# A change to a kernel

A Trainium2 kernel in raw Bass. Each change is traced through the code before it is run; then its result is given, and at the end why.

## The inputs

From the reference program:

~~~python
kernel_name = 'mk_gnn_ffn_d1_gnn_r8_90c850'
~~~

The reference program's inputs, by name, type and shape:

~~~text
x: float32 [1250, 768]
src: int32 [40000]
dst: int32 [40000]
L0_gnn_W1: float32 [768, 768]
L0_gnn_att_src1: float32 [768]
L0_gnn_att_dst1: float32 [768]
L0_gnn_b1: float32 [768]
L0_gnn_W2: float32 [768, 768]
L0_gnn_att_src2: float32 [768]
L0_gnn_att_dst2: float32 [768]
L0_gnn_b2: float32 [768]
L0_ffn_Wqk: float32 [768, 1536]
L0_ffn_bqk: float32 [1536]
L0_ffn_Wv: float32 [3, 768, 256]
L0_ffn_bv: float32 [3, 256]
L0_ffn_conv_w: float32 [256, 1, 3]
L0_ffn_conv_b: float32 [256]
L0_ffn_glob: float32 [4, 256]
L0_ffn_pos_bias: float32 [64, 64]
L0_ffn_Wg1: float32 [768, 32]
L0_ffn_bg1: float32 [32]
L0_ffn_Wg2: float32 [32, 3]
L0_ffn_bg2: float32 [3]
L0_ffn_Wp: float32 [768, 768]
L0_ffn_bp: float32 [768]
~~~

## The kernel

This version passes the check below. Parts that the changes do not touch are left out, as marked.

~~~python
import numpy as np
import concourse.bass as bass
from concourse import mybir
from contextlib import ExitStack
F32 = mybir.dt.float32
F32R = mybir.dt.float32r
BF16 = mybir.dt.bfloat16
FP16 = mybir.dt.float16
I32 = mybir.dt.int32
U16 = mybir.dt.uint16
BYTES = {F32: 4, F32R: 4, I32: 4, BF16: 2, FP16: 2, U16: 2}
ALU = mybir.AluOpType
ACT = mybir.ActivationFunctionType
AX = mybir.AxisListType
N = 1250
E = 40000
D = 768
# ... lines 18 to 20 left out
T = 125
NT = N // T
P = 128
KC = D // P
HALF = D // 2
HC = HD // P
G = 80
GE = E // G
ET = GE // T
W = 20
WP = (N + W - 1) // W
CTW = N + W
ACT_COLUMNS = 9
SHARES = 6
PER_TILE = G // NT
# ... lines 36 to 41 stand in the diff
NEG_SLOPE = 0.2
FAR = -1e30
ROUND = 12582912.0
WB = HD
WG = WB + GATE
BLOCKS = 3 * HEADS
SPAN = ((0, 418), (418, 416), (834, 416))
BANK = 512
SCALE = HD ** -0.5
TURNED_PARTS = (slice(0, 4), slice(4, NT))
Y_LOADS = (range(0, 1), range(1, 3), range(3, 8), range(8, 9), range(9, 10))
PARTS = ((1, 0), (0, 1), (0, 0))
HIGH_FIRST = ((0, 0), (0, 1), (1, 0))
class Own:
    def __init__(self, eng, sem):
        self.eng, self.sem, self.base, self.n = eng, sem, 0, 0
    def mark(self, ins):
        ins.then_inc(self.sem, 1)
        self.n += 1
    def wait(self):
        self.eng.wait_ge(self.sem, self.base + self.n)
# ... lines 63 to 73 left out
def program(nc, x, src, dst, gnn, ffn, out):
    ctx = ExitStack()
    with ctx:
        def sem(name):
            return ctx.enter_context(nc.semaphore(name))
# ... lines 79 to 88 left out
        ident = sb("ident", [P, P], F32, 0)
        ones = sb("ones", [P, P], F32, after("ident"))
        gate_scale = sb("gate_scale", [T, HEADS, NT], F32, after("ones"))
        asd = sb("asd", [T, NT, 2], F32, after("gate_scale"))
        ad_slope = sb("ad_slope", [T, NT], F32, after("asd"))
# ... lines 94 to 99 left out
        counts = sb("counts", [T, NT, N], U16, after("H_lo"))
        Wg = [sb("W_hi", [P, KC, WX], F32R, after("counts")), None]
# ... lines 102 to 104 left out
        Wraw = sb("Wraw", [P, KC, WX], F32, tensors["counts"][0])
# ... lines 106 to 143 left out
        ct_f = sb("ct_f", [T, 2, NT, T], F32, tensors["W_hi"][0])
        Wraw2 = sb("Wraw2", [P, KC, WX], F32, tensors["xall"][0])
        attb2 = sb("attb2", [P, 2, D], F32, after("Wraw2"))
        product = sb("product", [P, 2, D], F32, after("attb2"))
        h_next = sb("h_next", [T, NT, D], F32, tensors["xall"][0])
        asb = sb("asb", [T, NT, T], F32, max(after("xall"), after("product")))
        prob = sb("prob", [T, N], F32, after("asb"))
# ... lines 151 to 164 left out
        assert after("half2") <= tensors["asb"][0]
# ... lines 166 to 199 left out
        assert after("pexp") <= tensors["w_raw"][0] and after("w_raw") <= tensors["asb"][0]
# ... lines 201 to 209 left out
        PS = ctx.enter_context(nc.psum_tensor("PS", [P, 8, 512], F32))
        def blocks(bank, n):
            return PS[:, bank:bank + (n + 3) // 4, :].rearrange("p b (q c) -> p (b q) c", c=P)[:, 0:n, :]
        def bank(b, rows, cols):
            return PS[0:rows, b, 0:cols]
        edges_in, bases_in, x_in, w_in, att_in = (sem(s) for s in
            ("edges_in", "bases_in", "x_in", "w_in", "att_in"))
        dve_counts = sem("dve_counts")
        pool_own, dve_own, act_own = sem("pool_own"), sem("dve_own"), sem("act_own")
        consts_ready = sem("consts_ready")
        edge_rows_ready, edge_rows_turned, tables_ready = sem("edge_rows_ready"), sem("edge_rows_turned"), sem("tables_ready")
        x_head_in, stats_ready, sums_ready, means_ready, squares_ready, rstd_ready = (sem(s) for s in
            ("x_head_in", "stats_ready", "sums_ready", "means_ready", "squares_ready", "rstd_ready"))
        att_cols_ready = sem("att_cols_ready")
        w_hi_ready, w_lo_ready, att_hi_ready = sem("w_hi_ready"), sem("w_lo_ready"), sem("att_hi_ready")
        xn_ready, xn_turned, xt_raw_ready, xt_hi_ready, xt_lo_ready = (sem(s) for s in
            ("xn_ready", "xn_turned", "xt_raw_ready", "xt_hi_ready", "xt_lo_ready"))
        h_free = sem("h_free")
        h_done, h_hi_ready, h_lo_ready = (sem(s) for s in
            ("h_done", "h_hi_ready", "h_lo_ready"))
        onehots_ready, group_counted, window_free = (sem(s) for s in
            ("onehots_ready", "group_counted", "window_free"))
# ... lines 232 to 238 stand in the diff
        half_ready, x_again, x_plus_ready, x2_stored, var_ready, ln_ready, xn2_ready = (sem(s) for s in
            ("half_ready", "x_again", "x_plus_ready", "x2_stored", "var_ready", "ln_ready", "xn2_ready"))
        LAYER = [{name: sem(f"{name}_{l}") for name in (
            "bias_in", "slope_ready", "asb_turned", "asb_ready", "line_ready", "arg_ready", "exp_ready",
            "probs_ready", "probs_turned", "pt_hi", "pt_lo", "rows_done", "rows_out", "rows_turned",
            "xt_hi", "xt_lo", "msgs_done", "msgs_out")} for l in range(2)]
        ws_in, ws_hi, ws_lo, tabs_in, tri_ready = (sem(s) for s in ("ws_in", "ws_hi", "ws_lo", "tabs_in", "tri_ready"))
        group_done, group_hi, group_free, conv_ready, conv_hi = (sem(s) for s in
            ("group_done", "group_hi", "group_free", "conv_ready", "conv_hi"))
        scores_done, max_ready, pexp_ready, pexp_turned, pexp_hi, pexp_lo = (sem(s) for s in
            ("scores_done", "max_ready", "pexp_ready", "pexp_turned", "pexp_hi", "pexp_lo"))
        gate_arg, gate_exp, gate_ready = (sem(s) for s in ("gate_arg", "gate_exp", "gate_ready"))
        ys_stored = [sem("ys_stored_even"), sem("ys_stored_odd")]
        y_loaded = [sem(f"y_loaded_{n}") for n in range(len(Y_LOADS))]
        x2_loaded = [sem("x2_loaded"), sem("x2_last_loaded")]
        out_stored = [sem("out_stored_even"), sem("out_stored_odd")]
        bp_in, y_scaled, y_turned, yt_hi, yt_lo, x2_plus, proj_done, out_ready = (sem(s) for s in
            ("bp_in", "y_scaled", "y_turned", "yt_hi", "yt_lo", "x2_plus", "proj_done", "out_ready"))
        y_dram = nc.dram_tensor("y_scratch", [N, D], F32).ap()
        x2_dram = nc.dram_tensor("x2_scratch", [N, D], F32).ap()
        block = ctx.enter_context(nc.Block())
        def rows_in(eng, to, frm, s):
            eng.dma_start(to[0:120], frm[0:120]).then_inc(s, 16)
            eng.dma_start(to[120:T], frm[120:T]).then_inc(s, 16)
        def rows_out_to(eng, to, frm, s):
            eng.dma_start(to[0:120], frm[0:120, :]).then_inc(s, 16)
            eng.dma_start(to[120:T], frm[120:T, :]).then_inc(s, 16)
        def act_terms(l):
            L = LAYER[l]
# ... lines 268 to 274 stand in the diff
            act_slope_line(l, 0)
        def act_slope_line(l, d):
            L = LAYER[l]
            nc.scalar.activation(prob[:, :], asb[:, :, :].rearrange("p a b -> p (a b)"), ACT.Identity,
                                 bias=ad_slope[:, bass.ds(d, 1)], scale=NEG_SLOPE).then_inc(L["line_ready"], 1)
        def act_exp_edges(l, d):
            L = LAYER[l]
            nc.scalar.wait_ge(L["arg_ready"], d + 1)
            nc.scalar.activation(prob[:, :], prob[:, :], ACT.Exp).then_inc(L["exp_ready"], 1)
        def act_line(l, d):
            nc.scalar.wait_ge(LAYER[l]["probs_turned"], 2 * d)
            act_slope_line(l, d)
            act_exp_edges(l, d)
        def act_probs_high(l, d):
            L = LAYER[l]
            for h, part in enumerate(TURNED_PARTS):
                nc.scalar.wait_ge(L["probs_turned"], 2 * d + 1 + h)
                nc.scalar.activation(PT[0][:, part, :], blocks(0, NT)[0:T, part, 0:T], ACT.Copy).then_inc(L["pt_hi"], 1)
        def act_rows_high(l, d):
            L = LAYER[l]
            if l == 0:
                nc.scalar.wait_ge(L["rows_turned"], d + 1)
                nc.scalar.activation(XT[0][:, :, :], blocks(0, KC)[:, :, 0:T], ACT.Relu).then_inc(L["xt_hi"], 1)
            else:
                nc.scalar.wait_ge(L["rows_turned"], d + 1)
                nc.scalar.activation(xnT[0][:, :, bass.ds(d * T, T)], blocks(row_bank(l, d), KC)[:, :, 0:T], ACT.Copy).then_inc(L["xt_hi"], 1)
        def act_normalise(d):
            nc.scalar.wait_ge(ln_ready, d + 1)
            nc.scalar.activation(xn2[:, :], rows[:, :], ACT.Identity, bias=ln2[:, 3:4], scale=ln2[:, 2:3]).then_inc(xn2_ready, 1)
        def act_messages_next(l, d):
            L = LAYER[l]
# ... lines 306 to 332 stand in the diff
                act_rows_high(l, 0)
                with act.Fori(1, NT - 2) as d:
                    act_probs_high(l, d + 1)
                    act_line(l, d + 2)
                    act_messages_next(l, d - 1)
                    act_rows_high(l, d)
                act_probs_high(l, NT - 1)
                for d in (NT - 2, NT - 1):
                    act_messages_next(l, d - 1)
                    act_rows_high(l, d)
                act.wait_ge(L["rows_done"], 2 * NT)
# ... lines 344 to 350 stand in the diff
                with act.Fori(1, NT - 2) as d:
                    act_probs_high(l, d + 1)
                    act_line(l, d + 2)
                    act_rows_high(l, d - 1)
                    act_normalise(d)
                act_probs_high(l, NT - 1)
                for d in (NT - 2, NT - 1):
                    act_rows_high(l, d - 1)
                    act_normalise(d)
        def counts_of(d):
            return counts[:, bass.ds(d, 1), :].rearrange("p a b -> p (a b)")
        def dve_args(l, d, own):
            L, dve, cnt = LAYER[l], nc.vector, counts_of(d)
            ad = asd[:, bass.ds(d, 1), 1:2].rearrange("p a b -> p (a b)")
            src = asb[:, :, :].rearrange("p a b -> p (a b)")
            own.done(dve.tensor_scalar(far[:, :], cnt, 0.0, FAR, ALU.is_equal, ALU.mult))
            if isinstance(d, int) and d == 0:
                dve.wait_ge(L["asb_ready"], 1)
            own.mark(dve.memset(stat[:, 5:6], 0.0))
            own.done(dve.tensor_tensor_reduce(out=junk[:, :], in0=src, in1=far[:, :], scale=1.0, scalar=-3e38, op0=ALU.add, op1=ALU.max, accum_out=stat[:, 0:1]))
# ... lines 371 to 375 left out
        def dve_numerators(l, d, own):
            L, dve = LAYER[l], nc.vector
            dve.wait_ge(L["exp_ready"], d + 1)
            dve.scalar_tensor_tensor(prob[:, :], prob[:, :], 1.0, counts_of(d), ALU.mult, ALU.mult, accum_out=stat[:, 3:4]).then_inc(L["probs_ready"], 1)
            dve.wait_ge(L["probs_ready"], d + 1)
            own.done(dve.reciprocal(rden[:, bass.ds(d, 1)], stat[:, 3:4]))
# ... lines 382 to 387 left out
        def dve_probs_low(l, d):
            L, dve = LAYER[l], nc.vector
            dve.wait_ge(L["pt_hi"], 2 * d + 2)
            dve.tensor_tensor(PT[1][:, :, :], blocks(0, NT)[0:T, :, 0:T], PT[0][:, :, :].bitcast(F32), ALU.subtract).then_inc(L["pt_lo"], 1)
        def dve_rows_out(l, d):
            L, dve = LAYER[l], nc.vector
# ... lines 394 to 399 left out
            for h in range(2):
                part = slice(h * HALF, (h + 1) * HALF)
                dve.wait_ge(L["rows_done"], 2 * d + 1 + h)
                dve.scalar_tensor_tensor(rows[:, part], bank(3 + h, T, HALF), rden[:, bass.ds(d, 1)], other[:, part], ALU.mult, ALU.add).then_inc(L["rows_out"], 1)
        def dve_row_stats(d, own):
            dve = nc.vector
            dve.wait_ge(LAYER[1]["rows_out"], 2 * d + 2)
            for h in range(2):
                last = dve.bn_stats(bn2[:, h, :], rows[:, h * HALF:(h + 1) * HALF])
# ... lines 409 to 413 left out
        STAT_STEPS = 3
        def dve_rows_low(l, d):
            L, dve = LAYER[l], nc.vector
            dve.wait_ge(L["xt_hi"], d + 1)
            src = blocks(row_bank(l, d), KC)[:, :, 0:T]
            if l == 0:
                dve.scalar_tensor_tensor(XT[1][:, :, :], src, 0.0, XT[0][:, :, :].bitcast(F32), ALU.max, ALU.subtract).then_inc(L["xt_lo"], 1)
            else:
                at = bass.ds(d * T, T)
                dve.tensor_tensor(xnT[1][:, :, at], src, xnT[0][:, :, at].bitcast(F32), ALU.subtract).then_inc(L["xt_lo"], 1)
        def dve_slope(l):
            nc.vector.tensor_scalar(ad_slope[:, :], asd[:, :, 1], NEG_SLOPE, None, ALU.mult).then_inc(LAYER[l]["slope_ready"], 1)
# ... lines 426 to 432 stand in the diff
            dve_probs(l, 1, own)
            dve.wait_ge(L["bias_in"], 16)
            if l == 0:
                dve_rows_out(l, 0)
                dve_probs_low(l, 1)
                dve_probs(l, 2, own)
                dve_rows_low(l, 0)
                with dve.Fori(1, NT - 2) as d:
                    kept = own.enter(d - 1, PROB_STEPS)
                    dve_rows_out(l, d)
                    dve_probs_low(l, d + 1)
                    dve_probs(l, d + 2, own)
# ... lines 445 to 458 left out
                    dve_probs_low(l, d + 1)
                    dve_probs(l, d + 2, own, stats_of=d)
                    dve_rows_low(l, d - 1)
                    own.leave(kept, NT - 3)
                dve_rows_out(l, NT - 2)
                dve_probs_low(l, NT - 1)
                dve_row_stats(NT - 2, own)
                dve_rows_low(l, NT - 3)
                dve_rows_out(l, NT - 1)
                dve_row_stats(NT - 1, own)
                dve_rows_low(l, NT - 2)
        def row_bank(l, d):
# ... lines 471 to 482 stand in the diff
                if isinstance(d, int) and d == 0:
                    pe.wait_ge(L["asb_ready"], 1)
                if l == 0 and (not isinstance(d, int) or d >= 2):
                    pe.wait_ge(L["xt_lo"], d - 1)
                for s in range(NT):
                    last = pe.transpose(blocks(0, NT)[0:T, s, 0:T], prob[:, s * T:(s + 1) * T], ident[0:T, 0:T])
                    if s + 1 in (TURNED_PARTS[0].stop, NT):
                        last.then_inc(L["probs_turned"], 1)
            def mix(d):
                pe.wait_ge(L["pt_hi"], 2 * d + 1)
                for h in range(2):
                    if not isinstance(d, int) or d >= 1:
                        pe.wait_ge(L["rows_out"], 2 * d - 1 + h)
                    for n in range(3 * NT):
# ... lines 497 to 501 left out
                        last = pe.matmul(bank(3 + h, T, HALF), PT[a][:, s, :], H[b][:, s, h * HALF:(h + 1) * HALF], start=(n == 0), stop=(n == 3 * NT - 1))
                    last.then_inc(L["rows_done"], 1)
            def turn_out(d, n):
# ... lines 505 to 512 left out
                for k in range(KC):
                    last = pe.transpose(blocks(row_bank(l, d), KC)[:, k, 0:T], src[:, k * P:(k + 1) * P], ident[0:T, 0:T])
                last.then_inc(L["rows_turned"], 1)
            def next_messages(d):
                if l == 1:
                    return
                pe.wait_ge(w2_lo, 1)
                pe.wait_ge(L["xt_hi"], d + 1)
                pe.wait_ge(L["msgs_out"], d + 1)
                for h, (lo, hi) in enumerate(((0, HALF), (HALF, WX))):
                    for n in range(3 * KC):
                        if (h, n) == (0, 2 * KC):
                            pe.wait_ge(L["xt_lo"], d + 1)
                        (a, b), k = HIGH_FIRST[n // KC], n % KC
# ... lines 527 to 533 stand in the diff
            turn_probs(1)
            if l == 0:
                turn_out(0, 2)
                with pe.Fori(1, NT - 1) as d:
                    mix(d)
                    turn_probs(d + 1)
                    next_messages(d - 1)
                    turn_out(d, d + 2)
                mix(NT - 1)
                next_messages(NT - 2)
                turn_out(NT - 1, NT)
                next_messages(NT - 1)
            else:
# ... lines 547 to 583 left out
        def pe_columns(kind, e, groups=range(HC * 3)):
            slot = "qk".index(kind)
            nc.tensor.wait_ge(ws_lo, 3 * e + slot + 1)
            for n in groups:
                b = pe_group((kind, e, n))
                c, start, size = column_group(n)
                for m in range(3 * KC):
                    (x_, y_), k = PARTS[m // KC], m % KC
                    last = nc.tensor.matmul(bank(b, P, size), Ws[x_][slot][:, k, c * P:(c + 1) * P], xnT[y_][:, k, start:start + size],
                                            start=(m == 0), stop=(m == 3 * KC - 1))
                last.then_inc(group_done, 1)
        def pe_values(e, i):
# ... lines 596 to 598 left out
            for m in range(3 * KC):
                (x_, y_), k = PARTS[m // KC], m % KC
                last = nc.tensor.matmul(bank(b, T, width), xnT[x_][:, k, i * T:(i + 1) * T], Ws[y_][2][:, k, 0:width], start=(m == 0), stop=(m == 3 * KC - 1))
            last.then_inc(group_done, 1)
        def pe_scores(e, i):
# ... lines 604 to 608 left out
            for j in range(0, width, BANK):
                size = min(BANK, width - j)
                for m in range(3 * HC):
                    (x_, y_), c = PARTS[m // HC], m % HC
                    last = nc.tensor.matmul(bank(j // BANK, T, size), qT[x_][:, c, i * T:(i + 1) * T], kT[y_][:, c, j:j + size], start=(m == 0), stop=(m == 3 * HC - 1))
            last.then_inc(scores_done, 1)
        def pe_turn(e, i):
# ... lines 616 to 619 left out
            for s in range(i + 1):
                last = nc.tensor.transpose(blocks(3, NT)[0:T, s, 0:T], pexp[0:T, s * T:(s + 1) * T], ident[0:T, 0:T])
            last.then_inc(pexp_turned, 1)
        def pe_weighted(e, i):
# ... lines 624 to 626 left out
            for m in range(3 * (i + 1)):
                (x_, y_), s = PARTS[m // (i + 1)], m % (i + 1)
                last = nc.tensor.matmul(bank(b, T, HD), pT[x_][:, s, :], vs[y_][:, s, :], start=(m == 0), stop=(m == 3 * (i + 1) - 1))
            last.then_inc(group_done, 1)
        def turn_last(i):
# ... lines 632 to 634 left out
            for k in range(KC):
                last = nc.tensor.transpose(blocks(2 * (i % 2), KC)[:, k, 0:T], y_in[:, i, k * P:(k + 1) * P], ident[0:T, 0:T])
            last.then_inc(y_turned, 1)
        def pe_ffn(pe):
            pe_columns("q", 0, range(HC, 2 * HC))
            pe.wait_ge(LAYER[1]["xt_lo"], NT)
# ... lines 641 to 655 left out
        def act_weight(b):
# ... lines 657 to 661 left out
            nc.scalar.activation(Ws[0][b % 3][:, :, 0:width], w_raw[:, :, 0:width], ACT.Copy).then_inc(ws_hi, 1)
        def act_column_group(kind, e, n):
            to = (qT if kind == "q" else kT)[0]
# ... lines 665 to 667 left out
            nc.scalar.activation(to[:, c, start:start + size], bank(6 + u % 2, P, size), ACT.Identity, bias=bias_col(kind, e, c)).then_inc(group_hi, 1)
# ... lines 669 to 671 left out
        def act_conv_high(c):
            nc.scalar.wait_ge(conv_ready, c + 1)
            nc.scalar.activation(qT[0][:, c, :], pexp[:, :], ACT.Copy).then_inc(conv_hi, 1)
# ... lines 675 to 677 left out
        def act_values(e, i):
            u = USE["v", e, i]
            nc.scalar.wait_ge(group_done, u + 1)
            nc.scalar.activation(vs[0][:, i, :], bank(6 + u % 2, T, HD), ACT.Copy).then_inc(group_hi, 1)
        def act_exp(e, i):
            nc.scalar.wait_ge(max_ready, e * NT + i + 1)
            r = i % 2
            nc.scalar.activation(pexp[0:T, 0:seen(i)], PS[0:T, 0:3, :].rearrange("p b c -> p (b c)")[:, 0:seen(i)], ACT.Exp,
                                 bias=att_max[:, 2 + r:3 + r], scale=SCALE, accum_out=att_den[:, r:r + 1]).then_inc(pexp_ready, 1)
        def act_turned(e, i):
            nc.scalar.wait_ge(pexp_turned, e * NT + i + 1)
            nc.scalar.activation(pT[0][:, 0:i + 1, :], blocks(3, NT)[0:T, 0:i + 1, 0:T], ACT.Copy).then_inc(pexp_hi, 1)
        def scale(i):
            batch = [i in b for b in Y_LOADS].index(True)
            nc.scalar.wait_ge(y_loaded[batch], 32)
            for e in range(HEADS):
                part = y_in[:, i, e * HD:(e + 1) * HD]
                last = nc.scalar.activation(part, part, ACT.Copy, scale=gate_scale[:, e, i:i + 1])
            last.then_inc(y_scaled, 1)
        def last_high(i):
# ... lines 698 to 700 left out
            nc.scalar.activation(yT[0][:, i % 2, :, :], blocks(2 * (i % 2), KC)[:, :, 0:T], ACT.Copy).then_inc(yt_hi, 1)
# ... lines 702 to 729 left out
        def dve_column_group(kind, e, n):
            to = qT if kind == "q" else kT
# ... lines 732 to 734 left out
            nc.vector.scalar_tensor_tensor(to[1][:, c, start:start + size], bank(6 + u % 2, P, size), bias_col(kind, e, c),
                                           to[0][:, c, start:start + size].bitcast(F32), ALU.add, ALU.subtract).then_inc(group_free, 1)
# ... lines 737 to 739 left out
        def dve_first_queries(own):
# ... lines 741 to 743 left out
            def queries(groups):
                for n in groups:
# ... lines 746 to 748 left out
                    dve.tensor_scalar(q_raw[:, c, 1 + start:1 + start + size], bank(6 + u % 2, P, size), bias_col("q", 0, c), None, ALU.add).then_inc(group_free, 1)
# ... lines 750 to 790 left out
        def dve_values(e, i):
            u = USE["v", e, i]
            nc.vector.wait_ge(group_hi, HIGH["v", e, i] + 1)
            if e == 0:
                nc.vector.tensor_tensor(gate_h[:, i, :], PS[0:T, 6 + u % 2, HD:WG], bg1_b[:, :], ALU.add)
            nc.vector.tensor_tensor(vs[1][:, i, :], bank(6 + u % 2, T, HD), vs[0][:, i, :].bitcast(F32), ALU.subtract).then_inc(group_free, 1)
        def dve_max(e, i, own):
            dve, r = nc.vector, i % 2
            s = PS[0:T, 0:3, :].rearrange("p b c -> p (b c)")
# ... lines 800 to 803 left out
        def dve_turned(e, i):
            nc.vector.wait_ge(pexp_hi, e * NT + i + 1)
            nc.vector.tensor_tensor(pT[1][:, 0:i + 1, :], blocks(3, NT)[0:T, 0:i + 1, 0:T], pT[0][:, 0:i + 1, :].bitcast(F32), ALU.subtract).then_inc(pexp_lo, 1)
        def dve_weighted(e, i, own):
# ... lines 808 to 812 left out
            dve.scalar_tensor_tensor(ys_out[:, m % 2, :], bank(6 + u % 2, T, HD), att_den[:, 2 + r:3 + r],
                                     bv_b[:, e * HD:(e + 1) * HD], ALU.mult, ALU.add).then_inc(group_free, 1)
        def gate_less_max(own):
# ... lines 816 to 818 left out
            dve.tensor_tensor(gate_e[:, :, :], gate_e[:, :, :], gate_c[:, 0:1, :].to_broadcast([T, HEADS, NT]), ALU.subtract).then_inc(gate_arg, 1)
        def gate_over_sum(to, own):
# ... lines 821 to 824 left out
            return dve.tensor_tensor(to[:, :, :], gate_e[:, :, :], gate_c[:, 0:1, :].to_broadcast([T, HEADS, NT]), ALU.mult)
        def gate_logits(own):
# ... lines 827 to 829 left out
            for e in range(HEADS):
                own.done(dve.tensor_tensor(gate_t[:, :, :], gate_h[:, :, :], wg2_b[:, :, e:e + 1].rearrange("p a b -> p b a").to_broadcast([T, NT, GATE]), ALU.mult))
# ... lines 832 to 854 left out
        def turned_low(i):
            nc.vector.wait_ge(yt_hi, i + 1)
            nc.vector.tensor_tensor(yT[1][:, i % 2, :, :], blocks(2 * (i % 2), KC)[:, :, 0:T], yT[0][:, i % 2, :, :].bitcast(F32), ALU.subtract).then_inc(yt_lo, 1)
# ... lines 858 to 880 left out
        def pool_ffn(pool):
            pool.wait_ge(LAYER[1]["probs_ready"], NT)
# ... lines 883 to 893 left out
        def sp_ffn(sp):
            L = LAYER[1]
            sp.wait_ge(L["probs_ready"], NT)
            with nc.allow_non_contiguous_dma(reason="small tables, a column for each chunk"):
# ... lines 898 to 900 left out
            for to, frm in ((bg1_b, ffn["bg1"]), (bg2_b, ffn["bg2"])):
                sp.dma_start(to[:, :], frm.rearrange("(o n) -> o n", o=1).to_broadcast([T, frm.shape[0]])).then_inc(tabs_in, 16)
            sp.dma_start(wg2_b[:, :, :].rearrange("p a b -> p (a b)"), ffn["Wg2"].rearrange("(o a) b -> o (a b)", o=1).to_broadcast([T, GATE * HEADS])).then_inc(tabs_in, 16)
            sp.dma_start(bv_b[:, :], ffn["bv"].rearrange("(o a) b -> o (a b)", o=1).to_broadcast([T, D])).then_inc(tabs_in, 16)
        @block.sync
        def _(sp):
# ... lines 907 to 916 left out
            for c in range(KC):
                sp.dma_start(Wraw2[:, c, 0:D], gnn[1]["W"][c * P:(c + 1) * P, :]).then_inc(w2_in, 16)
            for a, name in enumerate(("as", "ad")):
                sp.dma_start(attb2[:, a, :], gnn[1][name].rearrange("(o n) -> o n", o=1).to_broadcast([P, D])).then_inc(att2_in, 16)
            sp.wait_ge(counts_ready, NT)
            sp.dma_start(bias_b[:, :], gnn[0]["b"].rearrange("(o n) -> o n", o=1).to_broadcast([T, D])).then_inc(LAYER[0]["bias_in"], 16)
            sp.wait_ge(LAYER[0]["rows_out"], 2 * NT)
            sp.dma_start(bias_b[:, :], gnn[1]["b"].rearrange("(o n) -> o n", o=1).to_broadcast([T, D])).then_inc(LAYER[1]["bias_in"], 16)
# ... lines 925 to 944 left out
            for d in range(NT):
                sp.wait_ge(LAYER[1]["rows_out"], 2 * d + 2)
# ... lines 947 to 961 left out
            for m in range(HEADS * NT):
# ... lines 963 to 967 left out
                if m == 0:
                    sp.wait_ge(conv_ready, HC)
                    sp.dma_start(bp_b[:, :], ffn["bp"].rearrange("(o n) -> o n", o=1).to_broadcast([T, D])).then_inc(bp_in, 16)
# ... lines 971 to 990 left out
        def messages_low(pool, i, n):
            pool.wait_ge(h_hi_ready, n)
            pool.tensor_tensor(H[1][:, bass.ds(i, 1), :].rearrange("p a d -> p (a d)"), h_raw[:, 0:D],
                               H[0][:, bass.ds(i, 1), :].rearrange("p a d -> p (a d)").bitcast(F32), ALU.subtract).then_inc(h_lo_ready, 1)
        @block.gpsimd
        def _(pool):
            own = Own(pool, pool_own)
            own.mark(pool.memset(ident[:, :], 0.0))
# ... lines 999 to 1003 left out
            pool.affine_select(out=ident[:, :], in_=ident[:, :], compare_op=ALU.not_equal, fill=1.0,
# ... lines 1005 to 1007 left out
            for t in range(NT):
                last = pool.tensor_copy(countsT[:, t, t * T:(t + 1) * T], ident[0:T, 0:T])
# ... lines 1010 to 1021 left out
            def next_scale(i):
                at = bass.ds(i, 1)
# ... lines 1024 to 1040 left out
            pool.wait_ge(att2_in, 32)
            for n in range(ACT_COLUMNS):
                if n >= 2:
                    pool.wait_ge(att2_act, n - 1)
                pool.tensor_tensor(product[:, n % 2, :], Wraw2[:, n // 2, 0:D], attb2[:, n % 2, :], ALU.mult).then_inc(product_ready, 1)
            pool.wait_ge(w2_hi, 1)
            pool.tensor_tensor(Wg[1][:, :, :], Wraw2[:, :, :], Wg[0][:, :, :].bitcast(F32), ALU.subtract).then_inc(w2_lo, 1)
            for s in range(1, NT, 2):
                pool.wait_ge(split_hi, s + 1)
                pool.tensor_tensor(H[1][:, s, :], h_next[:, s, :], H[0][:, s, :].bitcast(F32), ALU.subtract).then_inc(split_pool, 1)
            L = LAYER[1]
            pool.wait_ge(split_dve, NT // 2)
            pool.wait_ge(split_pool, NT // 2)
# ... lines 1054 to 1062 stand in the diff
                if d == NT // 2:
                    pool_weight(pool, 0)
            pool_ffn(pool)
            pool.wait_ge(bp_in, 16)
            for i in range(NT):
                pool.wait_ge(x2_loaded[i // (NT - 1)], 32)
                pool.tensor_tensor(x2_rows(i), x2_rows(i), bp_b[:, :], ALU.add).then_inc(x2_plus, 1)
        def normalise(i):
            nc.scalar.wait_ge(rstd_ready, i if not isinstance(i, int) or i >= 2 else 1)
            nc.scalar.activation(xn[:, :], xall[:, bass.ds(i, 1), :].rearrange("p a d -> p (a d)"), ACT.Identity,
                                 bias=shift[:, bass.ds(i, 1)], scale=rstd[:, bass.ds(i, 1)]).then_inc(xn_ready, 1)
        def squares(i):
            at = bass.ds(i, 1)
            if not isinstance(i, int):
                nc.scalar.wait_ge(squares_ready, i - 2)
            nc.scalar.activation(junk_x[0:T, :], xall[:, at, :].rearrange("p a d -> p (a d)"), ACT.Square, bias=mean_root[:, at], scale=D ** -0.5,
                                 accum_out=sums[:, at]).then_inc(squares_ready, 1)
        def act_rows(i):
# ... lines 1081 to 1084 left out
            nc.scalar.activation(XT[0][:, :, :], blocks(0, KC)[:, :, 0:T], ACT.Copy).then_inc(xt_hi_ready, 1)
# ... lines 1086 to 1088 left out
            nc.scalar.activation(xt_raw[:, :, :], blocks(0, KC)[:, :, 0:T], ACT.Copy).then_inc(xt_raw_ready, 1)
        def message_tile(i):
            return H[0][:, bass.ds(i, 1), :].rearrange("p a d -> p (a d)")
        def act_first_half(i):
# ... lines 1093 to 1095 left out
            nc.scalar.activation(h_raw[:, 0:HALF], bank(5, T, HALF), ACT.Copy)
            nc.scalar.activation(message_tile(i)[:, 0:HALF], bank(5, T, HALF), ACT.Copy).then_inc(h_free, 1)
        def act_second_half(i):
            nc.scalar.wait_ge(h_done, 2 * i + 2)
            nc.scalar.activation(h_raw[:, HALF:WX], bank(6, T, WX - HALF), ACT.Copy)
            nc.scalar.activation(message_tile(i)[:, HALF:D], bank(6, T, HALF), ACT.Copy).then_inc(h_hi_ready, 1)
            nc.scalar.activation(asd[:, bass.ds(i, 1), :].rearrange("p a b -> p (a b)"), PS[0:T, 6, HALF:HALF + 2], ACT.Copy).then_inc(h_free, 1)
        @block.scalar
        def _(act):
            act.dma_start(attb[:, 0, :], gnn[0]["as"].rearrange("(o n) -> o n", o=1).to_broadcast([P, D])).then_inc(att_in, 16)
            act.dma_start(attb[:, 1, :], gnn[0]["ad"].rearrange("(o n) -> o n", o=1).to_broadcast([P, D])).then_inc(att_in, 16)
            act.wait_ge(edge_rows_turned, 1)
            for b, t in ((0, tab_low), (1, tab_win)):
                for c in range(2):
                    act.activation(t[:, :, :, c].rearrange("p g t -> p t g"), bank(b, T, ET * G).rearrange("p (t g) -> p t g", t=ET), ACT.Copy)
            for b, t in ((2, tab_dst), (3, tab_high)):
                act.activation(t[:, :, :].rearrange("p a b -> p (a b)"), bank(b, T, ET * G), ACT.Copy)
            act.activation(flag[:, :], bank(4, 1, 1), ACT.Copy).then_inc(tables_ready, 1)
            act.wait_ge(w_in, 16 * KC)
            act.activation(Wg[0][:, :, 0:D], Wraw[:, :, 0:D], ACT.Copy).then_inc(w_hi_ready, 1)
# ... lines 1116 to 1119 left out
            act.activation(Wg[0][:, :, D:WX], Wraw[:, :, D:WX], ACT.Copy).then_inc(att_hi_ready, 1)
            act.wait_ge(x_in, 32)
            for i in range(2, NT):
                last = act.activation(xall[:, i, :], xall[:, i, :], ACT.Copy, accum_out=sums[:, i:i + 1])
            last.then_inc(sums_ready, 1)
            act.wait_ge(means_ready, 1)
            squares(2)
            act_first_half(0)
            with act.Fori(1, NT - 2) as i:
                act_rows(i)
                normalise(i + 1)
                squares(i + 2)
                act_first_half(i)
            for i in (NT - 2, NT - 1):
                act_rows(i)
                if i + 1 < NT:
                    normalise(i + 1)
# ... lines 1137 to 1143 stand in the diff
                act.activation(ct_f[:, d % 2, :, :], countsT[:, :, d * T:(d + 1) * T], ACT.Copy).then_inc(ct_conv, 1)
                if d == 0:
                    act_terms(0)
# ... lines 1147 to 1157 stand in the diff
            for i in range(1, NT):
                scale(i)
                last_high(i)
        def onehots(g, buf):
            for hot, n, tab in ((oh_src, OHS, tab_low), (oh_win, NT * W, tab_win)):
                last = nc.vector.tensor_tensor(hot[:, buf, :, :].rearrange("p t (n c) -> p t n c", c=2),
                                               iota[:, 0:n].rearrange("p (o n c) -> p o n c", o=1, c=2).to_broadcast([T, ET, n // 2, 2]),
                                               tab[:, bass.ds(g, 1), :, :].rearrange("p g t (o c) -> p (g t) o c", o=1).to_broadcast([T, ET, n // 2, 2]), ALU.is_equal)
            last.then_inc(onehots_ready, 1)
        def add_window(dve, q, buf, start):
            dve.wait_ge(group_counted, q + LAG)
            cols = countsT[:, :, bass.ds(start, W)]
# ... lines 1170 to 1176 stand in the diff
            nc.vector.memset(small[:, 0:1], 0.0).then_inc(window_free, LAG)
            nc.vector.memset(small[:, 7:8], 0.0).then_inc(group_counted, LAG - 1)
            dve.wait_ge(edges_in, 32)
            own.mark(nc.vector.tensor_copy(dst_f[:, :], dst_i[:, :]))
            own.done(nc.vector.tensor_scalar(src_high[:, :], src_i[:, :], -(T - 1) / 2, 1.0 / T, ALU.add, ALU.mult))
            own.done(nc.vector.tensor_scalar(src_high[:, :], src_high[:, :], ROUND, ROUND, ALU.add, ALU.subtract))
            own.mark(nc.vector.scalar_tensor_tensor(src_low[:, :], src_high[:, :], -float(T), src_i[:, :], ALU.mult, ALU.add))
            own.done(nc.vector.tensor_scalar(rel[:, :], dst_f[:, :], dst_f[:, 0:1], None, ALU.subtract))
            own.mark(nc.vector.scalar_tensor_tensor(win[:, :], src_high[:, :], float(W), rel[:, :], ALU.mult, ALU.add))
            own.mark(nc.vector.tensor_reduce(small[0:G, 1:2], rel[:, :], AX.X, ALU.max))
            own.done(nc.vector.tensor_reduce(small[0:G, 2:3], rel[:, :], AX.X, ALU.min))
            own.done(nc.vector.tensor_scalar(small[0:G, 3:4], small[0:G, 1:2], float(W - 1), None, ALU.is_gt))
            nc.vector.scalar_tensor_tensor(small[0:G, 4:5], small[0:G, 2:3], 0.0, small[0:G, 3:4], ALU.is_lt, ALU.add).then_inc(edge_rows_ready, 1)
            dve.wait_ge(x_head_in, 32)
            for i in range(2):
                for h in range(2):
                    last = nc.vector.bn_stats(bn[:, i, h, :], xall[:, i, h * HALF:(h + 1) * HALF])
# ... lines 1194 to 1201 left out
            for c in range(KC):
                for a in range(2):
                    own.done(nc.vector.tensor_tensor_reduce(out=junk_w[:, :], in0=Wraw[:, c, 0:D], in1=attb[:, a, :], scale=1.0, scalar=0.0,
                                                            op0=ALU.mult, op1=ALU.add, accum_out=Wraw[:, c, D + a:D + a + 1]))
# ... lines 1206 to 1211 left out
            with dve.If(spread == 0):
                def add_and_fill(i, b, fill=True):
                    q = i * PER_TILE + b
                    start = dve.value_load(bases[0:1, bass.ds(q + LAG, 1)], min_val=0, max_val=N - 1)
# ... lines 1216 to 1251 left out
            def attention_column(n):
                c, a = n // 2, n % 2
                own.done(nc.vector.tensor_tensor_reduce(out=junk_x[:, :], in0=Wraw2[:, c, 0:D], in1=attb2[:, a, :], scale=1.0, scalar=0.0,
                                                        op0=ALU.mult, op1=ALU.add, accum_out=Wraw2[:, c, D + a:D + a + 1]))
            dve.memset(stat[:, 7:8], 0.0).then_inc(LAYER[0]["msgs_out"], 1)
            dve.wait_ge(h_free, 2 * NT + 2)
            dve_slope(0)
            put_counts(dve, 0)
            dve.wait_ge(counts_ready, 1)
            dve_args(0, 0, own)
            put_counts(dve, 1)
            put_counts(dve, 2)
            dve_numerators(0, 0, own)
            dve.wait_ge(w2_in, 16 * KC)
# ... lines 1266 to 1273 stand in the diff
                dve.wait_ge(split_hi, s + 1)
                nc.vector.tensor_tensor(H[1][:, s, :], h_next[:, s, :], H[0][:, s, :].bitcast(F32), ALU.subtract).then_inc(split_dve, 1)
            dve_attention(1, own)
            dve_ffn(dve, own)
            for i in range(NT):
                if i + 1 < NT:
                    turned_low(i + 1)
                dve.wait_ge(proj_done, i + 1)
                dve.wait_ge(x2_plus, i + 1)
                if i >= 2:
                    dve.wait_ge(out_stored[i % 2], 32 * (i // 2))
                b = 4 + 2 * (i % 2)
                dve.tensor_tensor(out_sb[:, i % 2, :], PS[0:T, b:b + 2, :].rearrange("p b c -> p (b c)")[:, 0:D], x2_rows(i), ALU.add).then_inc(out_ready, 1)
        @block.tensor
        def _(pe):
            pe.wait_ge(consts_ready, 3)
            pe.wait_ge(edge_rows_ready, 1)
            for b, rows in enumerate((src_low, win, dst_f, src_high)):
                for t in range(ET):
                    nc.tensor.transpose(PS[0:T, b, t * G:(t + 1) * G], rows[:, t * T:(t + 1) * T], ident[0:G, 0:G])
            nc.tensor.matmul(bank(4, 1, 1), small[0:G, 4:5], ones[0:G, 0:1], start=True, stop=True).then_inc(edge_rows_turned, 1)
            def turn_rows(i):
# ... lines 1296 to 1298 left out
                for k in range(KC):
                    last = nc.tensor.transpose(blocks(0, KC)[:, k, 0:T], xn[:, k * P:(k + 1) * P], ident[0:T, 0:T])
                last.then_inc(xn_turned, 1)
            def messages(i, part=0, parts=1):
                todo = [(h, n) for h in range(2) for n in range(3 * KC)]
                size = len(todo) // parts
                for h, n in todo[part * size:(part + 1) * size]:
# ... lines 1306 to 1312 left out
                    lo, hi = ((0, HALF), (HALF, WX))[h]
                    (a, b), k = HIGH_FIRST[n // KC], n % KC
                    last = nc.tensor.matmul(bank(5 + h, T, hi - lo), XT[a][:, k, :], Wg[b][:, k, lo:hi], start=(n == 0), stop=(n == 3 * KC - 1))
                    if n == 3 * KC - 1:
                        last.then_inc(h_done, 1)
            def count(q, buf):
                pe.wait_ge(onehots_ready, q + 1)
                pe.wait_ge(window_free, q + 1)
                for t in range(ET):
                    last = nc.tensor.matmul(bank(WINDOW_BANKS[buf % RING], T, NT * W), oh_src[:, buf, t, 0:T], oh_win[:, buf, t, :], start=(t == 0), stop=(t == ET - 1))
# ... lines 1323 to 1342 left out
                messages(NT - 1)
                with pe.Fori(0, WP) as w:
                    with pe.Fori(0, G // RING) as j:
                        for b in range(RING):
                            count(w * G + j * RING + b, b)
            pe.wait_ge(h_free, 2 * NT + 2)
            pe.wait_ge(countsT_ready, 1)
            pe_terms(0)
            for d in range(NT):
                pe.wait_ge(ct_conv, d + 1)
                if d == 1:
                    pe.wait_ge(LAYER[0]["asb_ready"], 1)
# ... lines 1355 to 1363 stand in the diff
            def project(i):
                pe.wait_ge(yt_lo, i + 1)
                if i >= 2:
                    pe.wait_ge(out_ready, i - 1)
                b = 4 + 2 * (i % 2)
                to = PS[0:T, b:b + 2, :].rearrange("p b c -> p (b c)")
                for slot in range(3):
                    for m in range(3 * KC):
                        (x_, y_), k = PARTS[m // KC], m % KC
                        last = pe.matmul(to[:, slot * WB:(slot + 1) * WB], yT[x_][:, i % 2, k, :], Ws[y_][slot][:, k, 0:WB], start=(m == 0), stop=(m == 3 * KC - 1))
                last.then_inc(proj_done, 1)
            pe.wait_ge(ws_lo, BLOCKS + 3)
# ... lines 1376 to 1399 left out
~~~

## The check

Each version is built for the chip and then run in the instruction-level simulator with its race detector on. The run must end, and the outputs must be finite and agree with the reference within bounds. A version can fail by a data race, a semaphore race, a deadlock, NaN or inf, wrong values, a read of memory that it has not written, or a refusal by the build. The simulator fills memory that was never written with NaN and refuses most reads of bytes that still belong to an earlier tile.

## Change 1, to the kernel above

~~~diff
--- before.py
+++ after.py
@@ -36,6 +36,7 @@
 OHS = T + T % 2
 RING = 4
 WINDOW_BANKS = (2, 3, 4, 7)
+TERM_BANK = (3, 0)
 LAG = RING - 1
 WX = D + 2
 LN_EPS = 1e-5
@@ -232,7 +233,7 @@
         countsT_filled, countsT_ready = sem("countsT_filled"), sem("countsT_ready")
         ct_conv, ct_turned, counts_ready = (sem(s) for s in
             ("ct_conv", "ct_turned", "counts_ready"))
-        out_in = sem("out_in")
+        terms_in = sem("terms_in")
         w2_in, att2_in, product_ready, att2_act, att2_dve, w2_hi, w2_lo = (sem(s) for s in
             ("w2_in", "att2_in", "product_ready", "att2_act", "att2_dve", "w2_hi", "w2_lo"))
         split_hi, split_dve, split_pool = (sem(s) for s in ("split_hi", "split_dve", "split_pool"))
@@ -268,7 +269,7 @@
             if l == 0:
                 nc.scalar.wait_ge(h_lo_ready, NT)
             nc.scalar.wait_ge(L["asb_turned"], 1)
-            nc.scalar.activation(asb[:, :, :], blocks(0, NT)[0:T, :, 0:T], ACT.Copy).then_inc(L["asb_ready"], 1)
+            nc.scalar.activation(asb[:, :, :], blocks(TERM_BANK[l], NT)[0:T, :, 0:T], ACT.Copy).then_inc(L["asb_ready"], 1)
         def act_first_line(l):
             nc.scalar.wait_ge(LAYER[l]["asb_ready"], 1)
             nc.scalar.wait_ge(LAYER[l]["slope_ready"], 1)
@@ -306,27 +307,35 @@
             if l == 0:
                 nc.scalar.wait_ge(L["msgs_done"], d + 1)
                 to = h_next[:, bass.ds(d, 1), :].rearrange("p a d -> p (a d)")
+                nc.scalar.activation(asd[:, bass.ds(d, 1), :].rearrange("p a b -> p (a b)"), PS[0:T, 6, HALF:HALF + 2], ACT.Copy).then_inc(terms_in, 1)
                 nc.scalar.activation(to[:, 0:HALF], bank(5, T, HALF), ACT.Copy)
-                nc.scalar.activation(to[:, HALF:D], bank(6, T, HALF), ACT.Copy)
-                nc.scalar.activation(asd[:, bass.ds(d, 1), :].rearrange("p a b -> p (a b)"), PS[0:T, 6, HALF:HALF + 2], ACT.Copy).then_inc(L["msgs_out"], 1)
+                nc.scalar.activation(to[:, HALF:D], bank(6, T, HALF), ACT.Copy).then_inc(L["msgs_out"], 1)
         def act_split(s):
             nc.scalar.wait_ge(LAYER[0]["msgs_out"], s + 2)
             nc.scalar.activation(H[0][:, s, :], h_next[:, s, :], ACT.Copy).then_inc(split_hi, 1)
+        def act_column(n):
+            c, a = n // 2, n % 2
+            nc.scalar.wait_ge(product_ready, n + 1)
+            nc.scalar.activation(product[:, a, :], product[:, a, :], ACT.Copy, accum_out=Wraw2[:, c, D + a:D + a + 1]).then_inc(att2_act, 1)
         def act_attention(l):
             L = LAYER[l]
             act = nc.scalar
             if l == 1:
                 act_terms(l)
                 act_first_line(l)
+                act_split(NT - 1)
                 act_exp_edges(l, 0)
             act_probs_high(l, 0)
             act.wait_ge(L["probs_turned"], 2)
             act_slope_line(l, 1)
             if l == 0:
+                for n in range(NT - 5, ACT_COLUMNS):
+                    act_column(n)
+            act_exp_edges(l, 1)
+            if l == 0:
                 act.wait_ge(att2_act, ACT_COLUMNS)
                 act.wait_ge(att2_dve, 1)
                 act.activation(Wg[0][:, :, :], Wraw2[:, :, :], ACT.Copy).then_inc(w2_hi, 1)
-            act_exp_edges(l, 1)
             act_probs_high(l, 1)
             act_line(l, 2)
             if l == 0:
@@ -344,7 +353,6 @@
                 for s in range(NT - 1):
                     act_split(s)
                 act_messages_next(l, NT - 1)
-                act_split(NT - 1)
             else:
                 act_normalise(0)
                 act_weight(0)
@@ -426,7 +434,7 @@
         def dve_attention(l, own):
             L, dve = LAYER[l], nc.vector
             if l == 1:
-                dve.wait_ge(LAYER[0]["msgs_out"], NT + 1)
+                dve.wait_ge(terms_in, NT)
                 dve_slope(l)
                 dve_probs(l, 0, own)
             dve_probs_low(l, 0)
@@ -471,12 +479,12 @@
             return 5 if l == 1 and not (isinstance(d, int) and d >= NT - 2) else 0
         def pe_terms(l):
             for s in range(NT):
-                last = nc.tensor.transpose(blocks(0, NT)[0:T, s, 0:T], asd[:, s, 0:1].to_broadcast([T, T]), ident[0:T, 0:T])
+                last = nc.tensor.transpose(blocks(TERM_BANK[l], NT)[0:T, s, 0:T], asd[:, s, 0:1].to_broadcast([T, T]), ident[0:T, 0:T])
             last.then_inc(LAYER[l]["asb_turned"], 1)
         def pe_attention(l):
             L, pe = LAYER[l], nc.tensor
             if l == 1:
-                pe.wait_ge(LAYER[0]["msgs_out"], NT + 1)
+                pe.wait_ge(terms_in, NT)
                 pe_terms(l)
             def turn_probs(d):
                 pe.wait_ge(L["probs_ready"], d + 1)
@@ -527,7 +535,9 @@
                         last = pe.matmul(bank(5 + h, T, hi - lo), XT[a][:, k, :], Wg[b][:, k, lo:hi], start=(n == 0), stop=(n == 3 * KC - 1))
                 last.then_inc(L["msgs_done"], 1)
             turn_probs(0)
-            if l == 1:
+            if l == 0:
+                pe.wait_ge(counts_ready, NT)
+            else:
                 pe.wait_ge(split_dve, NT // 2)
                 pe.wait_ge(split_pool, NT // 2)
             mix(0)
@@ -1054,9 +1064,13 @@
             pool.memset(half2[:, :], -0.5).then_inc(half_ready, 1)
             pool.wait_ge(L["bias_in"], 16)
             pool.wait_ge(half_ready, 1)
-            for d in range(NT):
+            def add_bias(d):
                 pool.wait_ge(x_again, 32 * (d + 1))
                 pool.tensor_tensor(x_plus[:, :], x_plus[:, :], bias_b[:, :], ALU.add).then_inc(x_plus_ready, 1)
+            add_bias(0)
+            for d in range(NT):
+                if d + 1 < NT:
+                    add_bias(d + 1)
                 pool.wait_ge(var_ready, d + 1)
                 own.done(pool.tensor_tensor(ln2[:, 2:3], ln2[:, 1:2], half2[:, :], ALU.pow))
                 pool.tensor_tensor(ln2[:, 3:4], ln2[:, 0:1], ln2[:, 2:3], ALU.mult).then_inc(ln_ready, 1)
@@ -1137,7 +1151,6 @@
                 act_first_half(i)
             act_second_half(NT - 1)
             act.wait_ge(countsT_ready, 1)
-            column = 0
             for d in range(NT):
                 if d >= 2:
                     act.wait_ge(ct_turned, d - 1)
@@ -1147,11 +1160,8 @@
                     act_first_line(0)
                 if d == 3:
                     act_exp_edges(0, 0)
-                while column < min(ACT_COLUMNS, (d - 1) * ACT_COLUMNS // (NT - 2)):
-                    act.wait_ge(product_ready, column + 1)
-                    c, a = column // 2, column % 2
-                    act.activation(product[:, a, :], product[:, a, :], ACT.Copy, accum_out=Wraw2[:, c, D + a:D + a + 1]).then_inc(att2_act, 1)
-                    column += 1
+                if d >= 5:
+                    act_column(d - 5)
             act_attention(0)
             act_attention(1)
             act_ffn(act)
@@ -1170,7 +1180,7 @@
             nc.vector.tensor_tensor(cols, bank(WINDOW_BANKS[buf % RING], T, NT * W).rearrange("p (a b) -> p a b", a=NT), cols, ALU.add).then_inc(window_free, 1)
         def put_counts(dve, d):
             dve.wait_ge(ct_turned, d + 1)
-            nc.vector.tensor_copy(counts[:, d, :].rearrange("p (a b) -> p a b", a=NT), blocks(3 * (1 - d % 2), NT)[0:T, :, 0:T]).then_inc(counts_ready, 1)
+            nc.vector.tensor_copy(counts[:, d, :].rearrange("p (a b) -> p a b", a=NT), blocks(3 * (d % 2), NT)[0:T, :, 0:T]).then_inc(counts_ready, 1)
         @block.vector
         def _(dve):
             own = Own(dve, dve_own)
@@ -1266,8 +1276,8 @@
             dve.wait_ge(att2_in, 32)
             for d in range(3, NT):
                 put_counts(dve, d)
-                if d < 3 + 2 * KC - ACT_COLUMNS:
-                    attention_column(ACT_COLUMNS + d - 3)
+            for n in range(ACT_COLUMNS, 2 * KC):
+                attention_column(n)
             dve.memset(stat[:, 6:7], 0.0).then_inc(att2_dve, 1)
             dve_attention(0, own)
             for s in range(0, NT, 2):
@@ -1355,9 +1365,9 @@
                 if d >= 2:
                     pe.wait_ge(counts_ready, d - 1)
                 for s in range(NT):
-                    last = nc.tensor.transpose(blocks(3 * (1 - d % 2), NT)[0:T, s, 0:T], ct_f[:, d % 2, s, :], ident[0:T, 0:T])
+                    last = nc.tensor.transpose(blocks(3 * (d % 2), NT)[0:T, s, 0:T], ct_f[:, d % 2, s, :], ident[0:T, 0:T])
                 last.then_inc(ct_turned, 1)
-            pe.wait_ge(counts_ready, NT)
+            pe.wait_ge(counts_ready, NT - 1)
             pe_attention(0)
             pe_attention(1)
             pe_ffn(pe)
~~~

### Trace

1. The diff, in its order:
 - `TERM_BANK = (3, 0)`: the layer-0 attention terms go to PSUM banks 3-5, layer 1 stays in 0-2.
 - Semaphore `out_in` goes, `terms_in` comes.
 - `act_terms`: reads `blocks(TERM_BANK[l], NT)`.
 - `act_messages_next`: `asd` is copied first and increments `terms_in`; `msgs_out` moves to the last `h_next` copy.
 - `act_column`: new helper. In `act_attention`, `act_split(NT - 1)` moves to layer 1, columns 5-8 are added, and the `w2_hi` copy follows `act_exp_edges(l, 1)`.
 - `dve_attention` and `pe_attention`: layer 1 waits `terms_in >= NT`.
 - `pe_terms`: writes `TERM_BANK[l]`. In layer 0 a `counts_ready >= NT` wait stands before `mix(0)`.
 - Pool: `add_bias(d + 1)` runs one tile ahead on `x_plus`.
 - ACT count loop: `act_column(d - 5)` for d >= 5.
 - Count banks swap parity; DVE columns 9-11 follow all `put_counts`; PE's wait after the loop becomes `NT - 1`.

2. PSUM banks of the counts. Ten 128-column blocks take three banks. Layer-0 terms fill 3-5. Count d=0 writes 0-2, d=1 writes 3-5, d=2 writes 0-2, d=9 writes 3-5. Does d=1 overwrite terms that ACT still reads? PE at `d == 1` waits `asb_ready >= 1`, incremented by the activation that reads them. Are banks 3-5 free for the terms? `h_free >= 2 * NT + 2` covers ACT's bank-5 reads, and `countsT_ready` stands before `pe_terms(0)` for the window banks. Both waits also precede d=0 on banks 0-2. For d=2 the wait is `counts_ready >= 1` (d=0 read), for d=9 it is 8 (d=7 read). Producer and consumer both use `3 * (d % 2)`.

3. The relaxed wait. After the loop PE needs `counts_ready >= 9`, so the DVE reads of d=0..8 are finished. `turn_probs(0)` writes banks 0-2, whose last count was d=8. Count 9 may still be read in 3-5, different banks. `mix(0)` writes banks 3 and 4 and is behind `counts_ready >= NT`. No bank collision follows.

4. Does the earlier `probs_turned` expose an overlay? `ct_f` stands on `W_hi`, which ACT overwrites in the `w2_hi` copy. ACT first waits `att2_dve >= 1`, and DVE gives that only after `put_counts(9)` waited `ct_turned >= 10`. PE therefore finished reading `ct_f`. The new order is safe here.

5. ACT columns: d=5..9 gives n=0..4, then `range(NT - 5, ACT_COLUMNS)` gives 5..8, nine in all, matching `att2_act >= ACT_COLUMNS`. Pool writes product n after `att2_act >= n - 1`, meaning column n-2 is finished, which last used the same half of `product`. `act_column` waits `product_ready >= n + 1`. At d=5, column 0 needs product 0, which needs no column. Product 2 needs column 0, and column 2 comes at d=7. No cycle.

6. Can the count loop lock up? At d=3 ACT needs `ct_turned >= 2`, then `arg_ready >= 1`. DVE's `dve_args(0, 0)` needs `counts_ready >= 1` and `asb_ready`, both available by then. `put_counts(2)` needs `ct_turned >= 3`; ACT converted d=2 before the exponent. DVE's numerator then gets `exp_ready`. At d=9 the conversion precedes `act_column(4)`, so PE and `put_counts(9)` can run. After that DVE runs columns 9-11, `att2_dve`, then `dve_probs_low(0, 0)` on `pt_hi >= 2`, which ACT produces from `probs_turned` 1 and 2. ACT's `act_exp_edges(0, 1)` needs `arg_ready >= 2`; no printed DVE wait before it depends on `w2_hi`. PE needs `w2_lo` only in `next_messages`. The order closes.

7. DVE columns 9-11 after the counts write `junk_x` and `Wraw2[:, c, D + a]`. The `w2_in` and `att2_in` waits remain in front. `h_next` overlays `Wraw2`, but its first write needs `msgs_done`, behind `w2_lo`, `w2_hi` and `att2_dve`. Formerly these columns preceded the last `counts_ready`; now SP's `bias_b` load, released by `counts_ready >= NT`, can overlap them, as can ACT's first `PT[0]` write. That matters only if `junk_x` shares bytes with `bias_b` or `PT`. The placement lines are left out, so this remains open.

8. `terms_in`. Calls of `act_messages_next` in layer 0: 0..6 in the `Fori`, then 7, 8, and 9, giving exactly 10. At 10 all `asd` tiles are written. `dve_slope(1)` rewrites `ad_slope`, whose layer-0 readers are earlier on ACT, a strict FIFO. `pe_terms(1)` writes banks 0-2 while ACT may still read 5 and 6, which are other banks. Are 0-2 free? `terms_in` 10 follows `msgs_done` 10, and `next_messages(9)` waited for `xt_hi` 10 and `xt_lo` 10, so both readers of the turned rows are finished. `msgs_out` sits on the last of three activations, so PE cannot reuse 5 or 6 early.

9. `asb` is rewritten in `act_terms(1)`. The last DVE reader, the arguments of d=9, preceded `arg_ready` 10, which ACT consumed long before. The old protection survives.

10. The moved split. DVE's loop needs `split_hi` up to 9, from `act_split(0..8)`; split 8 waits `msgs_out >= 10`, made of the initial 1 plus nine tiles. Pool's s=9 needs `split_hi` 10. ACT reaches split 9 after `act_first_line(1)`, which needs `slope_ready` from DVE and `asb_turned` from PE, neither dependent on split 9. PE's `mix(0)` waits `split_dve` and `split_pool`, both obtainable. That wait also implies all `h_next` copies left banks 5 and 6 before layer 1 turns rows into bank 5. `H[0][:, 9]` is written after `rows_done >= 2 * NT`, so layer 0's mixes are over. Pool's layer-1 scratch over `h_next` is behind both split waits; SP's lines there are left out.

11. Pool look-ahead with one `x_plus`. Pool adds tile 0, then tile 1 before `var_ready >= 1`. Tile 1's load must come after DVE consumed tile 0. SP's printed `rows_out >= 2 * d + 2` wait allows that, though the load lines are left out. `rows_out` of tile 0 needs only the first `x_plus_ready`, already given. A middle trip d=4 waits `x_again >= 192`, released once rows 4 are out; `var_ready` 5 does not need Pool's statistics of tile 4. At d=9 there is no further add. A cycle would need the load of d+1 to await `ln_ready` of d, and no printed line does that.

12. `terms_in` replaces `out_in` one for one, and no printed line uses `out_in`. The new PSUM operands are ACT and DVE reads plus fp32 TensorE transposes, legal per the Trainium skill's PSUM page, and no transpose block crosses a bank.

13. Weighing: no printed line gives a fault. The riskiest new access is `turn_probs(0)` into banks 0-2 while count 9 is being read, closed by the parity swap and `pe.wait_ge(counts_ready, NT - 1)` with the full wait before `mix(0)`. The residual risk is a data race through the hidden placement of `junk_x`. The forecast is a pass.

Verdict before the run: it passes the check (chance of passing: 82 in 100).

### Result

The version passed the check.

## Why change 1 passed

A near version failed with a data race:

~~~text
PsumBankConflict: PSUM bank conflict (core 0): PE WRITE(PS) and the earlier Activation READ(PS) both use PSUM bank 5, partitions 0-31, and nothing orders them: the earlier instruction is Activation instruction #216 and engine PE is only synchronized with Activation instructions through #215.
Prior Instruction I-993 : ACT Activation out=[dt.float32@h_next_107_set+6912:[[7680, 125], [1, 384]]] in=[dt.float32@PS_set+2560:[[4096, 125], [1, 384]], 0, 1, 0] func=ActivationFunctionType.Copy 
[cut]
~~~

From that version to this one:

~~~diff
--- before.py
+++ after.py
@@ -37,4 +37,5 @@
 RING = 4
 WINDOW_BANKS = (2, 3, 4, 7)
+TERM_BANK = (3, 0)
 LAG = RING - 1
 WX = D + 2
@@ -269,5 +270,5 @@
                 nc.scalar.wait_ge(h_lo_ready, NT)
             nc.scalar.wait_ge(L["asb_turned"], 1)
-            nc.scalar.activation(asb[:, :, :], blocks(3, NT)[0:T, :, 0:T], ACT.Copy).then_inc(L["asb_ready"], 1)
+            nc.scalar.activation(asb[:, :, :], blocks(TERM_BANK[l], NT)[0:T, :, 0:T], ACT.Copy).then_inc(L["asb_ready"], 1)
         def act_first_line(l):
             nc.scalar.wait_ge(LAYER[l]["asb_ready"], 1)
@@ -479,5 +480,5 @@
         def pe_terms(l):
             for s in range(NT):
-                last = nc.tensor.transpose(blocks(3, NT)[0:T, s, 0:T], asd[:, s, 0:1].to_broadcast([T, T]), ident[0:T, 0:T])
+                last = nc.tensor.transpose(blocks(TERM_BANK[l], NT)[0:T, s, 0:T], asd[:, s, 0:1].to_broadcast([T, T]), ident[0:T, 0:T])
             last.then_inc(LAYER[l]["asb_turned"], 1)
         def pe_attention(l):
~~~

The place most easily broken is the start of layer 1. The change splits the hand-off in `act_messages_next`: `asd` is copied first and increments `terms_in`; only then do two activations read banks 5 and 6 into `h_next`. PE now waits only `pe.wait_ge(terms_in, NT)` before `pe_terms(1)`, so for tile 9 both of those reads may still be under way.

`TERM_BANK = (3, 0)` keeps this right: ten 128-column blocks from bank 0 fill banks 0-2, which ACT is not reading. They are free, because `next_messages(9)` had waited for `xt_hi` and `xt_lo` at 10.

The near version used `blocks(3, NT)` in both layers, so its terms filled banks 3-5. Its message names ACT #216, reading `PS_set+2560`, which is 5 × 512, bank 5, into `h_next` at 6912 = 9 × 768, tile 9. PE is synchronized only through #215, by its position the `asd` copy that increments `terms_in`.

The rule, from the message and the Trainium skill's PSUM page, is that two engines must not be unordered on one bank and quadrant. Reuse of bank 5 in layer 1 by `turn_out` comes after `mix(0)`, whose `split_pool` wait needs `act_split(NT - 1)`, issued after the bank reads.

On a chip. No chip run of this version is shown, and a pass in the simulator leaves that open.

The trace in hindsight. The forecast was right. Step 8 decided it: it lets `pe_terms(1)` write banks 0-2 "while ACT may still read 5 and 6", which is the overlap that fails in the near version. Step 10 closes the later use of bank 5. Step 13 names `turn_probs(0)` as the riskiest access; the near run shows that the layer-1 terms were at least as exposed.

Steps 7, 10 and 11 rest partly on left-out lines: the placement of `junk_x`, and SP's scratch and `x_plus` loads. The pass settles them for the simulator: the race detector reported nothing there.

To carry over. When a semaphore increment is moved ahead of other PSUM reads in the same group, list the banks that the later reads still use and check that what the waiting engine writes next lies in other banks, or is ordered behind those reads by another wait.
